# A change to a kernel

A Trainium2 kernel in Tile. Each change is traced through the code before it is run; then its result is given, and at the end why.

## The inputs

From the reference program:

~~~python
kernel_name = 'mk_macaron_d1_jaxref_r4_72aa84'
_drawn_inputs = setup_inputs
def setup_inputs(seed: int=0):
    np.random.seed(seed)
    _w = jnp.asarray
    def _L0_attn_setup():
        import jax, jax.numpy as jnp
        import numpy as np
        B, S, D = (2, 512, 512)
        N_HEADS, N_KV_HEADS = (16, 4)
        HEAD_DIM = D // N_HEADS
        def _apply_rope(xh, positions):
            Dh = xh.shape[-1]
            half = Dh // 2
            freqs = 1.0 / 10000.0 ** (jnp.arange(half, dtype=jnp.float32) / half)
            angles = positions[:, None].astype(jnp.float32) * freqs[None, :]
            cos, sin = (jnp.cos(angles), jnp.sin(angles))
            xp = xh.reshape(*xh.shape[:-1], half, 2)
            x0, x1 = (xp[..., 0], xp[..., 1])
            r0 = x0 * cos - x1 * sin
            r1 = x0 * sin + x1 * cos
            return jnp.stack([r0, r1], axis=-1).reshape(xh.shape)
        key = jax.random.key(seed)
        ks = jax.random.split(key, 5)
        x = jax.random.normal(ks[0], (B, S, D), dtype=jnp.float32)
        W_q = jax.random.normal(ks[1], (D, D), dtype=jnp.float32) * 0.02
        W_k = jax.random.normal(ks[2], (D, N_KV_HEADS * HEAD_DIM), dtype=jnp.float32) * 0.02
        W_v = jax.random.normal(ks[3], (D, N_KV_HEADS * HEAD_DIM), dtype=jnp.float32) * 0.02
        W_o = jax.random.normal(ks[4], (D, D), dtype=jnp.float32) * 0.02
        return {'x': x, 'W_q': W_q, 'W_k': W_k, 'W_v': W_v, 'W_o': W_o}
    _L0_attn_in = _L0_attn_setup()
    def _L0_ffn_setup():
        import jax, jax.numpy as jnp
        import numpy as np
        def _sparsify_2to4(h):
            B, S, I = h.shape
            g = h.reshape(B, S, I // 4, 4)
            a = jnp.abs(g)
            _, idx = jax.lax.top_k(a, 2)
            pos = jnp.arange(4)
            mask = (pos == idx[..., 0:1]) | (pos == idx[..., 1:2])
            return (g * mask.astype(g.dtype)).reshape(B, S, I)
        key = jax.random.key(seed)
        k1, k2, k3, k4 = jax.random.split(key, 4)
        B, S, H, I = (4, 512, 512, 2048)
        x = jax.random.normal(k1, (B, S, H), dtype=jnp.float32)
        w_gate = jax.random.normal(k2, (H, I), dtype=jnp.float32) / np.sqrt(H)
        w_up = jax.random.normal(k3, (H, I), dtype=jnp.float32) / np.sqrt(H)
        w_down = jax.random.normal(k4, (I, H), dtype=jnp.float32) / np.sqrt(I)
        return {'x': x, 'w_gate': w_gate, 'w_up': w_up, 'w_down': w_down}
    _L0_ffn_in = _L0_ffn_setup()
    _d = {'L0_attn_x': _L0_attn_in['x'], 'L0_attn_W_q': _L0_attn_in['W_q'], 'L0_attn_W_k': _L0_attn_in['W_k'], 'L0_attn_W_v': _L0_attn_in['W_v'], 'L0_attn_W_o': _L0_attn_in['W_o'], 'L0_ffn_w_gate': _L0_ffn_in['w_gate'], 'L0_ffn_w_up': _L0_ffn_in['w_up'], 'L0_ffn_w_down': _L0_ffn_in['w_down']}
    _x0 = _d['L0_attn_x']
    _d['L0_attn_x'] = jax.random.normal(jax.random.fold_in(jax.random.key(seed), 1), (8, 512, 512), dtype=_x0.dtype)
    del _x0
    return _d
def setup_inputs(seed=0):
    import zlib
    import numpy as np
    out = dict(_drawn_inputs(seed))
    spreads = {}
    factors = {'L0_attn_W_q': 8.0, 'L0_attn_W_k': 8.0, 'L0_attn_W_v': 5.002, 'L0_attn_W_o': 5.093}
    for name, (base, spread) in spreads.items():
        noise = np.random.default_rng([zlib.crc32(name.encode()), seed]).standard_normal(out[name].shape)
        drawn = base * np.exp(spread * noise) if base else spread * noise
        out[name] = jnp.asarray(drawn.astype(out[name].dtype))
    for name, factor in factors.items():
        out[name] = (out[name] * factor).astype(out[name].dtype)
    return out
~~~

## The kernel

This version passes the check below.

~~~python
import math
from contextlib import ExitStack
from functools import partial
import concourse.bass as bass
import concourse.tile as tile
from concourse import mybir
from concourse._compat import with_exitstack
from concourse.masks import make_identity
FP = mybir.dt.float32
BF = mybir.dt.bfloat16
AF = mybir.ActivationFunctionType
ALU = mybir.AluOpType
AX = mybir.AxisListType
PSUM = bass.MemoryType.PSUM
P = 128
N_HEADS, N_KV, HD = 16, 4, 32
EPS = 1e-5
SWAP = [i ^ 1 for i in range(32)]
@with_exitstack
def macaron_block(
    ctx: ExitStack,
    tc: tile.TileContext,
    x: bass.AP,
    w_gate: bass.AP,
    w_up: bass.AP,
    w_down: bass.AP,
    w_q: bass.AP,
    w_k: bass.AP,
    w_v: bass.AP,
    w_o: bass.AP,
    rope: bass.AP,
    out: bass.AP,
):
    nc = tc.nc
    B, S, D = x.shape
    ND = D // P
    NT = S // P
    NCH = w_gate.shape[0]
    KV = N_KV * HD
    HALF = S // 2
    const = ctx.enter_context(tc.tile_pool(name="const", bufs=1))
    dram = ctx.enter_context(tc.tile_pool(name="dram", bufs=1, space=bass.MemoryType.DRAM))
    xp = ctx.enter_context(tc.tile_pool(name="xp", bufs=1))
    xtp = ctx.enter_context(tc.tile_pool(name="xtp", bufs=2))
    hp = ctx.enter_context(tc.tile_pool(name="hp", bufs=3))
    ep = ctx.enter_context(tc.tile_pool(name="ep", bufs=2))
    wdp = ctx.enter_context(tc.tile_pool(name="wdp", bufs=3))
    sp = ctx.enter_context(tc.tile_pool(name="sp", bufs=1))
    wap = ctx.enter_context(tc.tile_pool(name="wap", bufs=1))
    qkvp = ctx.enter_context(tc.tile_pool(name="qkvp", bufs=1))
    pp = ctx.enter_context(tc.tile_pool(name="pp", bufs=2))
    work = ctx.enter_context(tc.tile_pool(name="work", bufs=4))
    small = ctx.enter_context(tc.tile_pool(name="small", bufs=3))
    ps_mm = ctx.enter_context(tc.tile_pool(name="ps_mm", bufs=3, space=PSUM))
    ps_sc = ctx.enter_context(tc.tile_pool(name="ps_sc", bufs=1, space=PSUM))
    ps_acc = ctx.enter_context(tc.tile_pool(name="ps_acc", bufs=1, space=PSUM))
    ident = const.tile([P, P], FP, name="ident")
    make_identity(nc, ident)
    identb = const.tile([P, P], BF, name="identb")
    nc.vector.tensor_copy(identb, ident)
    ones = const.tile([P, P], BF, name="ones")
    nc.vector.memset(ones, 1.0)
    ones32 = const.tile([P, HD], FP, name="ones32")
    nc.vector.memset(ones32, 1.0)
    minus_half = const.tile([P, 1], FP, name="minus_half")
    nc.vector.memset(minus_half, -0.5)
    tokens = []
    for b in range(B):
        between = [dram.tile([S, D], FP, name=f"x{i}_{b}") for i in (1, 2)]
        tokens.append([x[b], *between, out[b]])
    def load_x(b, i):
        xb = xp.tile([P, NT, D], FP, tag="x", name="x")
        for t in range(NT):
            nc.sync.dma_start(out=xb[:, t, :], in_=tokens[b][i][t * P : (t + 1) * P, :])
        return xb
    xs = {(0, 0): load_x(0, 0)}
    wg, wu = [], []
    for c in range(NCH):
        g = [const.tile([P, ND, P], FP, name=f"wg_{c}_{r}") for r in range(4)]
        u = [const.tile([P, ND, P], FP, name=f"wu_{c}_{r}") for r in range(4)]
        for r in range(4):
            nc.sync.dma_start(out=g[r], in_=w_gate[c, r])
            nc.sync.dma_start(out=u[r], in_=w_up[c, r])
        wg.append(g)
        wu.append(u)
    pieces = []
    for i in range(2):
        z = const.tile([P, NT, N_KV, HD], BF, name=f"z_{i}")
        nc.vector.memset(z, 0.0)
        pieces.append(z)
    n_copies = [0]
    def evacuate(dst, src):
        n_copies[0] += 1
        if n_copies[0] % 2:
            nc.scalar.copy(dst, src)
        else:
            nc.vector.tensor_copy(dst, src)
    def transposed(parts):
        kind = parts[0].dtype
        tr = ps_mm.tile([P, 4, P], kind, tag="mm", name="tr")
        for c, part in enumerate(parts):
            nc.tensor.transpose(tr[:, c, :], part, ident if kind == FP else identb)
        return tr
    def layernorm_t(xb, got, src=None):
        got["xT"] = xT = xtp.tile([P, ND, S], FP, tag="xT", name="xT")
        for t in range(NT):
            xn = work.tile([P, D], FP, tag="w", name="xn")
            if xb is None:
                nc.sync.dma_start(out=xn, in_=src[t * P : (t + 1) * P, :])
                xt = xn
            else:
                xt = xb[:, t, :]
            st = small.tile([P, 6], FP, tag="st", name="st")
            nc.vector.bn_stats(out=st, in_=xt)
            mv = small.tile([P, 2], FP, tag="mv", name="mv")
            nc.vector.bn_aggr(out=mv, in_=st)
            rs = small.tile([P, 3], FP, tag="rs", name="rs")
            va, r0, q = rs[:, 0:1], rs[:, 1:2], rs[:, 2:3]
            nc.gpsimd.tensor_scalar(va, mv[:, 1:2], EPS, None, ALU.add)
            nc.gpsimd.tensor_tensor(r0, va, minus_half, ALU.pow)
            for _ in range(2):
                nc.gpsimd.tensor_tensor(q, r0, r0, ALU.mult)
                nc.gpsimd.tensor_tensor(q, q, va, ALU.mult)
                nc.gpsimd.tensor_scalar(q, q, -0.5, 1.5, ALU.mult, ALU.add)
                nc.gpsimd.tensor_tensor(r0, r0, q, ALU.mult)
            nc.vector.tensor_scalar(xn, xt, mv[:, 0:1], r0, ALU.subtract, ALU.mult)
            yield 1
            tr = transposed([xn[:, c * P : (c + 1) * P] for c in range(ND)])
            evacuate(xT[:, :, t * P : (t + 1) * P], tr)
            yield 1
    def keep_two_of_four(h, sums=None, halves=(0, 1)):
        for half in halves:
            cols = slice(half * HALF, (half + 1) * HALF)
            hh = h[:, :, cols]
            a = sp.tile([P, 4, HALF], FP, tag="a", name="a")
            nc.scalar.activation(a, hh, AF.Abs)
            m = sp.tile([P, 8, HALF], BF, tag="m", name="m")
            g01, g23, g02, g13, g03, g12, s0, s1 = (m[:, i, :] for i in range(8))
            nc.vector.tensor_tensor(m[:, 0:2, :], a[:, 0:4:2, :], a[:, 1:4:2, :], ALU.is_ge)
            nc.vector.tensor_tensor(m[:, 2:4, :], a[:, 0:2, :], a[:, 2:4, :], ALU.is_ge)
            nc.vector.tensor_tensor(g03, a[:, 0, :], a[:, 3, :], ALU.is_ge)
            nc.vector.tensor_tensor(g12, a[:, 1, :], a[:, 2, :], ALU.is_ge)
            yield
            nc.vector.tensor_tensor(s0, g01, g02, ALU.add)
            nc.vector.tensor_tensor(s0, s0, g03, ALU.add)
            nc.vector.tensor_tensor(s1, g12, g13, ALU.add)
            nc.vector.tensor_tensor(s1, s1, g01, ALU.subtract)
            nc.vector.tensor_tensor(g02, g02, g12, ALU.add)
            nc.vector.tensor_tensor(g02, g23, g02, ALU.subtract)
            nc.vector.tensor_tensor(g03, g03, g13, ALU.add)
            nc.vector.tensor_tensor(g03, g03, g23, ALU.add)
            yield
            for r, (s, op, n) in enumerate(
                ((s0, ALU.is_ge, 2.0), (s1, ALU.is_ge, 1.0), (g02, ALU.is_ge, 0.0), (g03, ALU.is_le, 1.0))
            ):
                nc.vector.scalar_tensor_tensor(hh[:, r, :], s, n, hh[:, r, :], op, ALU.mult)
            if sums is not None:
                (h11, h21), (h12, h22) = ([h[:, i::2, :HALF], h[:, i::2, HALF:]] for i in range(2))
                if half == 0:
                    nc.gpsimd.tensor_tensor(sums[:, 2], h11, h12, ALU.add)
                else:
                    nc.gpsimd.tensor_tensor(sums[:, 1], h21, h22, ALU.add)
                    nc.gpsimd.tensor_tensor(sums[:, 0], h11, h22, ALU.add)
                    nc.gpsimd.tensor_tensor(h12, h12, h22, ALU.subtract)
                    nc.gpsimd.tensor_tensor(h21, h21, h11, ALU.subtract)
            yield
    sparsity = [iter(())]
    owed = []
    HD2 = D // 2
    PRODUCTS = (
        ("11", "12-22", ((0, 1, 1), (1, 1, 1))),
        ("11+12", "22", ((0, 0, -1), (0, 1, 1))),
        ("22", "21-11", ((0, 0, 1), (1, 0, 1))),
        ("21+22", "11", ((1, 0, 1), (1, 1, -1))),
        ("11+22", "11+22", ((0, 0, 1), (1, 1, 1))),
        ("12-22", "21+22", ((0, 0, 1),)),
        ("21-11", "11+12", ((1, 1, 1),)),
    )
    combined = {
        (g, name): dram.tile([P, 4, HD2], FP, name=f"wd_{g}_{i}")
        for g in range(NCH // 2)
        for i, name in enumerate(("11+22", "12-22", "21-11", "11+12", "21+22"))
    }
    def combine_down():
        for c in range(NCH):
            raw = pp.tile([P, 4, D], FP, tag="p", name="raw")
            nc.sync.dma_start(out=raw, in_=w_down[c])
            quarter = {f"{i + 1}{j + 1}": raw[:, i::2, j * HD2 : (j + 1) * HD2] for i in range(2) for j in range(2)}
            sums = wap.tile([P, 6, 2, HD2], FP, tag="wa", name="sums")
            for i, name in enumerate(("11+22", "12-22", "21-11", "11+12", "21+22")):
                op = ALU.add if name[2] == "+" else ALU.subtract
                nc.vector.tensor_tensor(sums[:, i], quarter[name[:2]], quarter[name[3:]], op)
                nc.sync.dma_start(out=combined[c // 2, name][:, c % 2 * 2 : c % 2 * 2 + 2, :], in_=sums[:, i])
            yield 1
    def down_weights(g, name):
        w = wdp.tile([P, 4, HD2], FP, tag="wd", name="wd")
        if (g, name) in combined:
            nc.sync.dma_start(out=w, in_=combined[g, name])
        else:
            i = int(name[0]) - 1
            for q in range(2):
                nc.sync.dma_start(
                    out=w[:, 2 * q : 2 * q + 2, :], in_=w_down[2 * g + q][:, i::2, i * HD2 : (i + 1) * HD2]
                )
        return w
    def ffn(b, final, last):
        xT = normed[b, final]["xT"]
        done = tokens[b][3 if final else 1]
        def store(xb, ts):
            for t in ts:
                nc.sync.dma_start(out=done[t * P : (t + 1) * P, :], in_=xb[:, t, :])
        def products(hs, g):
            operands = []
            def load():
                if len(operands) < len(PRODUCTS):
                    operands.append(down_weights(g, PRODUCTS[len(operands)][1]))
            def product(i):
                name, _, quarters = PRODUCTS[i]
                y = ps_mm.tile([P, 2, HD2], FP, tag="mm", name="y")
                for t in range(2):
                    for n in range(4):
                        h, e = hs[n // 2]
                        if name in ("11+22", "21+22", "11+12"):
                            part = e[:, ("11+22", "21+22", "11+12").index(name), n % 2, :]
                        else:
                            row, col = int(name[0]) - 1, int(name[1]) - 1
                            part = h[:, 2 * (n % 2) + col, row * HALF : (row + 1) * HALF]
                        nc.tensor.matmul(
                            out=y[:, t, :],
                            lhsT=part[:, t * P : (t + 1) * P],
                            rhs=operands[i][:, n, :],
                            start=(n == 0),
                            stop=(n == 3),
                        )
                load()
                xb = xs[b, final]
                for half, side, sign in quarters:
                    to = xb[:, 2 * half : 2 * half + 2, side * HD2 : (side + 1) * HD2]
                    nc.vector.scalar_tensor_tensor(to, y, 0.5 * sign, to, ALU.mult, ALU.add)
                if g == NCH // 2 - 1 and i >= 5:
                    store(xb, (0, 1) if i == 5 else (2, 3))
            for _ in range(3):
                load()
            return [partial(product, i) for i in range(len(PRODUCTS))]
        def down(h, w, c, t):
            xb = xs[b, final]
            y = ps_mm.tile([P, D], FP, tag="mm", name="y")
            for r in range(4):
                nc.tensor.matmul(
                    out=y, lhsT=h[:, r, t * P : (t + 1) * P], rhs=w[:, r, :], start=(r == 0), stop=(r == 3)
                )
            nc.vector.scalar_tensor_tensor(xb[:, t, :], y, 0.5, xb[:, t, :], ALU.mult, ALU.add)
            if c == NCH - 1:
                store(xb, (t,))
        def hidden(h, c, r, cols):
            n = cols.stop - cols.start
            gate = ps_mm.tile([P, n], FP, tag="mm", name="gate")
            up = ps_mm.tile([P, n], FP, tag="mm", name="up")
            for ps, w in ((gate, wg[c][r]), (up, wu[c][r])):
                for k in range(ND):
                    nc.tensor.matmul(
                        out=ps, lhsT=w[:, k, :], rhs=xT[:, k, cols], start=(k == 0), stop=(k == ND - 1)
                    )
                if ps is gate:
                    nc.scalar.activation(h[:, r, cols], gate, AF.Silu)
                else:
                    nc.vector.tensor_tensor(h[:, r, cols], h[:, r, cols], up, ALU.mult)
                yield n / S
        hs = []
        for c in range(NCH):
            plain = last and c >= NCH - 2
            parts = 2 if last and c == NCH - 1 else 1
            h = hp.tile([P, 4, S], FP, tag="h", name="h")
            if plain:
                w = pp.tile([P, 4, D], FP, tag="p", name="wd_plain")
                nc.sync.dma_start(out=w, in_=w_down[c])
                e = None
            else:
                e = ep.tile([P, 3, 2, HALF], FP, tag="e", name="e")
            for part in range(parts):
                cols = slice(part * S // parts, (part + 1) * S // parts)
                for r in range(4):
                    for groups in hidden(h, c, r, cols):
                        yield groups
                        next(sparsity[0], None)
                    if c % 2 == 0:
                        n = 0 if r == 0 else 2
                    elif part == 0 and r == 0:
                        n = 1
                    else:
                        n = 2 if part == parts - 1 and r in (1, 2) else 0
                    for y in owed[:n]:
                        y()
                        yield 1
                    del owed[:n]
                    if c == 1 and r == 1 and (b, final) not in xs:
                        xs[b, final] = load_x(b, 2 if final else 0)
                for _ in sparsity[0]:
                    pass
                sparsity[0] = keep_two_of_four(h, e, range(part * 2 // parts, (part + 1) * 2 // parts))
                next(sparsity[0])
            hs.append((h, e))
            if plain:
                owed.extend(partial(down, h, w, c, t) for t in range(NT))
            elif c % 2:
                owed.extend(products(hs[-2:], c // 2))
    def rotated(dst, ps, scale, cs):
        sw = work.tile([P, S], FP, tag="w", name="sw")
        nc.vector.stream_shuffle(sw, ps, SWAP)
        nc.vector.scalar_tensor_tensor(dst, ps, scale, cs[:, 0, :], ALU.mult, ALU.mult)
        nc.vector.scalar_tensor_tensor(sw, sw, scale, cs[:, 1, :], ALU.mult, ALU.mult)
        nc.vector.tensor_tensor(dst, dst, sw, ALU.add)
    def attention(b):
        wa = wap.tile([P, ND, D + 2 * KV], FP, tag="wa", name="wqkv")
        for src, at in ((w_k, D), (w_q, 0), (w_v, D + KV)):
            nc.sync.dma_start(
                out=wa[:, :, at : at + src.shape[1]], in_=src.rearrange("(c p) n -> p c n", p=P)
            )
        cs = pp.tile([P, 4, S], FP, tag="p", name="cs")
        nc.sync.dma_start(out=cs[:, :2, :], in_=rope.rearrange("a p s -> p a s"))
        got = {}
        yield from layernorm_t(None, got, tokens[b][1])
        xT = got["xT"]
        qT = qkvp.tile([P, ND, S], FP, tag="qT", name="qT")
        kT = qkvp.tile([P, S], FP, tag="kT", name="kT")
        v = qkvp.tile([P, NT, KV], FP, tag="v", name="v")
        def projected(dst, at, scale):
            ps = ps_mm.tile([P, S], FP, tag="mm", name="proj")
            for k in range(ND):
                nc.tensor.matmul(
                    out=ps, lhsT=wa[:, k, at : at + P], rhs=xT[:, k, :], start=(k == 0), stop=(k == ND - 1)
                )
            rotated(dst, ps, scale, cs)
        projected(kT, D, 1.0)
        yield 2
        for c in range(ND):
            projected(qT[:, c, :], c * P, 1.0 / math.sqrt(HD))
            yield 2
        vps = ps_mm.tile([P, NT, KV], FP, tag="mm", name="vps")
        for t in range(NT):
            for k in range(ND):
                nc.tensor.matmul(
                    out=vps[:, t, :],
                    lhsT=xT[:, k, t * P : (t + 1) * P],
                    rhs=wa[:, k, D + KV : D + 2 * KV],
                    start=(k == 0),
                    stop=(k == ND - 1),
                )
        nc.scalar.copy(v, vps)
        yield 2
        heads = [slice(kv * HD, (kv + 1) * HD) for kv in range(N_KV)]
        def scores(c, t, nm):
            sc = ps_sc.tile([P, N_KV, S], FP, tag="sc", name="sc")
            for kv, rows in enumerate(heads):
                nc.tensor.matmul(
                    out=sc[:, kv, :], lhsT=qT[rows, c, t * P : (t + 1) * P], rhs=kT[rows, :], start=True, stop=True
                )
            nc.vector.tensor_reduce(nm[:, t, :], sc, AX.X, ALU.max, negate=True)
        def in_pieces(c, nm):
            z = pieces[c % 2]
            nc.vector.tensor_copy(z[:, :, :, 0], nm)
            for i in (1, 2):
                nc.vector.tensor_tensor(nm, nm, z[:, :, :, i - 1], ALU.subtract)
                nc.vector.tensor_copy(z[:, :, :, i], nm)
        def pieces_by_row(c):
            tr = transposed([pieces[c % 2][:, t, :, :].rearrange("p h d -> p (h d)") for t in range(NT)])
            mT = small.tile([P, S], BF, tag="mT", name="mT", bufs=2)
            evacuate(mT, tr.rearrange("p t q -> p (t q)"))
            return mT
        def exponentials(c, t, mT):
            st = ps_sc.tile([P, N_KV, S], FP, tag="sc", name="st")
            for kv, rows in enumerate(heads):
                nc.tensor.matmul(
                    out=st[:, kv, :], lhsT=kT[rows, t * P : (t + 1) * P], rhs=qT[rows, c, :], start=True, stop=False
                )
            for kv in range(N_KV):
                rows = slice(kv * HD, kv * HD + 3)
                nc.tensor.matmul(out=st[:, kv, :], lhsT=ones[rows, :], rhs=mT[rows, :], start=False, stop=True)
            p = pp.tile([P, N_KV, S], FP, tag="p", name="p")
            nc.scalar.activation(p, st, AF.Exp)
            return p
        def weighted(t, ops, p, before):
            for kv, rows in enumerate(heads):
                nc.tensor.matmul(
                    out=ops[rows, :], lhsT=v[:, t, rows], rhs=p[:, kv, :], start=(t == 0), stop=(t == NT - 1)
                )
            if before is not None:
                nc.gpsimd.tensor_tensor(p, p, before, ALU.add)
        def divided(c, ops, p):
            den = ps_mm.tile([P, S], FP, tag="mm", name="den")
            for kv, rows in enumerate(heads):
                nc.tensor.matmul(out=den[rows, :], lhsT=ones32, rhs=p[:, kv, :], start=True, stop=True)
            rT = work.tile([P, S], FP, tag="w", name="rT")
            nc.vector.reciprocal(rT, den)
            nc.vector.tensor_tensor(qT[:, c, :], ops, rT, ALU.mult)
        def maxima():
            return small.tile([P, NT, N_KV], FP, tag="nm", name="nm")
        nm = maxima()
        for t in range(NT):
            scores(0, t, nm)
            yield 4
        in_pieces(0, nm)
        yield 4
        mT = pieces_by_row(0)
        last = None
        for c in range(ND):
            ops = None
            nm = maxima()
            p = before = None
            for t in range(NT):
                if t == 1 and last is not None:
                    divided(*last)
                    last = None
                if t:
                    if t == 1:
                        ops = ps_acc.tile([P, S], FP, tag="acc", name="ops")
                    weighted(t - 1, ops, p, before)
                if c + 1 < ND:
                    scores(c + 1, t, nm)
                yield 4
                before, p = p, exponentials(c, t, mT)
                yield 4
            weighted(NT - 1, ops, p, before)
            if c + 1 < ND:
                in_pieces(c + 1, nm)
                yield 4
                mT = pieces_by_row(c + 1)
            else:
                yield 4
            last = (c, ops, p)
        yield 4
        divided(*last)
        wo = wap.tile([P, ND, D + 2 * KV], FP, tag="wa", name="wo")
        nc.sync.dma_start(out=wo[:, :, :D], in_=w_o.rearrange("(c p) n -> p c n", p=P))
        for t in range(NT):
            xt = work.tile([P, D], FP, tag="w", name="xt")
            nc.sync.dma_start(out=xt, in_=tokens[b][1][t * P : (t + 1) * P, :])
            y = ps_mm.tile([P, D], FP, tag="mm", name="y")
            for k in range(ND):
                nc.tensor.matmul(
                    out=y, lhsT=qT[:, k, t * P : (t + 1) * P], rhs=wo[:, k, :D], start=(k == 0), stop=(k == ND - 1)
                )
            nc.vector.tensor_tensor(xt, y, xt, ALU.add)
            nc.sync.dma_start(out=tokens[b][2][t * P : (t + 1) * P, :], in_=xt)
            yield 2
    normed = {(b, i): {} for b in range(B) for i in range(2)}
    blocks = [(0, 0), (1, 0)]
    for b in range(2, B):
        blocks += [(b, 0), (b - 2, 1)]
    blocks += [(B - 2, 1), (B - 1, 1)]
    WIDTH = 8 * NCH + 7 * NCH // 2
    ATTENTION = 2 * NT + 2 * (ND + 2) + 4 * NT + 4 + ND * (8 * NT + 4) + 4 + 2 * NT
    def normalised(b, i):
        return layernorm_t(None, normed[b, i], tokens[b][2 * i])
    def place(b, i):
        return WIDTH * blocks.index((b, i))
    sides = []
    for b, i in blocks[1:]:
        sides.append((place(b, i) - 11, place(b, i) - 2, 2 * NT, partial(normalised, b, i)))
    at = 0
    for b in range(B):
        left = place(B - 1, 1) - 12 - at
        first = max(at, place(b, 0) + WIDTH + 19)
        if first % WIDTH > 26:
            first += WIDTH - first % WIDTH
        last = min(place(b, 1) - 12, max(at + left / (B - b), first + 1.4 * WIDTH))
        sides.append((first, last, ATTENTION, partial(attention, b)))
        at = last
    sides.append((8, 30, NCH, combine_down))
    sides.sort(key=lambda s: s[0])
    for _ in layernorm_t(xs[0, 0], normed[0, 0]):
        pass
    n, running = 7.0, []
    for b, i in blocks:
        for groups in ffn(b, i, (b, i) == blocks[-1]):
            n += groups
            while sides and sides[0][0] <= n:
                first, last, weight, stage = sides.pop(0)
                running.append([first, last, weight, stage(), 0.0])
            for side in list(running):
                first, last, weight, stage, done = side
                due = weight * min(1.0, (n - first) / (last - first))
                while side[4] < due:
                    step = next(stage, None)
                    if step is None:
                        running.remove(side)
                        break
                    side[4] += step
    for i, y in enumerate(owed):
        for _ in sparsity[0] if i == 2 else ():
            pass
        y()
def _rope_tables(seq):
    import numpy as np
    half = HD // 2
    freqs = np.float32(1.0) / np.float32(10000.0) ** (np.arange(half, dtype=np.float32) / np.float32(half))
    angles = np.arange(seq, dtype=np.float32)[None, :] * np.repeat(freqs, 2)[:, None]
    sign = np.where(np.arange(HD) % 2 == 0, np.float32(-1), np.float32(1))[:, None]
    tables = np.stack([np.cos(angles), sign * np.sin(angles)])
    return np.ascontiguousarray(np.tile(tables, (1, P // HD, 1)).astype(np.float32))
def kernel(**inputs):
    import numpy as np
    import concourse.bacc as bacc
    from concourse.bass_utils import run_bass_kernel_spmd
    def given(name):
        return np.asarray(inputs[name])
    x = given("L0_attn_x")
    B, S, D = x.shape
    def by_groups(w):
        ff = w.shape[1]
        w = w.reshape(D // P, P, ff // (4 * P), P, 4)
        return w.transpose(2, 4, 1, 0, 3)
    w_down = given("L0_ffn_w_down")
    laid_out = {
        "x": x,
        "w_gate": by_groups(given("L0_ffn_w_gate")),
        "w_up": by_groups(given("L0_ffn_w_up")),
        "w_down": w_down.reshape(w_down.shape[0] // (4 * P), P, 4, D),
        "w_q": given("L0_attn_W_q"),
        "w_k": given("L0_attn_W_k"),
        "w_v": given("L0_attn_W_v"),
        "w_o": given("L0_attn_W_o"),
        "rope": _rope_tables(S),
    }
    nc = bacc.Bacc("TRN2", target_bir_lowering=False, num_devices=1)
    arrays, args = {}, []
    for name, a in laid_out.items():
        a = np.ascontiguousarray(a)
        arrays[f"in_{name}"] = a
        args.append(nc.dram_tensor(f"in_{name}", a.shape, mybir.dt.from_np(a.dtype), kind="ExternalInput").ap())
    args.append(nc.dram_tensor("out_0", (B, S, D), FP, kind="ExternalOutput").ap())
    with tile.TileContext(nc) as tc:
        macaron_block(tc, *args)
    r = run_bass_kernel_spmd(nc, [arrays], core_ids=[0])
    return r.results[0]["out_0"]
~~~

## The check

Each version is built for the chip and then run in the instruction-level simulator with its race detector on. The run must end, and the outputs must be finite and agree with the reference within bounds. A version can fail by a data race, a semaphore race, a deadlock, NaN or inf, wrong values, a read of memory that it has not written, or a refusal by the build. The simulator fills memory that was never written with NaN and refuses most reads of bytes that still belong to an earlier tile. Tile gives a tile its slot at its first write; tiles of one tag take their slots in the order in which the code first writes them, while other ready work may be reordered; a deadlock over slots is found when the kernel is built.

## Change 1, to the kernel above

~~~diff
--- before.py
+++ after.py
@@ -49,21 +49,13 @@
     wap = ctx.enter_context(tc.tile_pool(name="wap", bufs=1))
     qkvp = ctx.enter_context(tc.tile_pool(name="qkvp", bufs=1))
     pp = ctx.enter_context(tc.tile_pool(name="pp", bufs=2))
-    work = ctx.enter_context(tc.tile_pool(name="work", bufs=4))
-    small = ctx.enter_context(tc.tile_pool(name="small", bufs=3))
+    xnp = ctx.enter_context(tc.tile_pool(name="xnp", bufs=4))
+    work = ctx.enter_context(tc.tile_pool(name="work", bufs=2))
+    small = ctx.enter_context(tc.tile_pool(name="small", bufs=4))
     ps_mm = ctx.enter_context(tc.tile_pool(name="ps_mm", bufs=3, space=PSUM))
     ps_sc = ctx.enter_context(tc.tile_pool(name="ps_sc", bufs=1, space=PSUM))
     ps_acc = ctx.enter_context(tc.tile_pool(name="ps_acc", bufs=1, space=PSUM))
-    ident = const.tile([P, P], FP, name="ident")
-    make_identity(nc, ident)
-    identb = const.tile([P, P], BF, name="identb")
-    nc.vector.tensor_copy(identb, ident)
-    ones = const.tile([P, P], BF, name="ones")
-    nc.vector.memset(ones, 1.0)
-    ones32 = const.tile([P, HD], FP, name="ones32")
-    nc.vector.memset(ones32, 1.0)
-    minus_half = const.tile([P, 1], FP, name="minus_half")
-    nc.vector.memset(minus_half, -0.5)
+    ctx.enter_context(tc.manual_schedule())
     tokens = []
     for b in range(B):
         between = [dram.tile([S, D], FP, name=f"x{i}_{b}") for i in (1, 2)]
@@ -83,39 +75,44 @@
             nc.sync.dma_start(out=u[r], in_=w_up[c, r])
         wg.append(g)
         wu.append(u)
+    ident = const.tile([P, P], FP, name="ident")
+    make_identity(nc, ident)
+    minus_half = const.tile([P, 1], FP, name="minus_half")
+    nc.vector.memset(minus_half, -0.5)
+    ones = const.tile([P, P], BF, name="ones")
+    nc.vector.memset(ones, 1.0)
+    ones32 = const.tile([P, HD], FP, name="ones32")
+    nc.vector.memset(ones32, 1.0)
+    dummy = const.tile([P, 1], FP, name="dummy")
+    nc.vector.memset(dummy, 0.0)
     pieces = []
     for i in range(2):
         z = const.tile([P, NT, N_KV, HD], BF, name=f"z_{i}")
         nc.vector.memset(z, 0.0)
         pieces.append(z)
-    n_copies = [0]
-    def evacuate(dst, src):
-        n_copies[0] += 1
-        if n_copies[0] % 2:
-            nc.scalar.copy(dst, src)
-        else:
-            nc.vector.tensor_copy(dst, src)
+    identb = const.tile([P, P], BF, name="identb")
+    def function(f):
+        nc.scalar.activation(dummy, dummy, f)
     def transposed(parts):
         kind = parts[0].dtype
         tr = ps_mm.tile([P, 4, P], kind, tag="mm", name="tr")
         for c, part in enumerate(parts):
             nc.tensor.transpose(tr[:, c, :], part, ident if kind == FP else identb)
         return tr
-    def layernorm_t(xb, got, src=None):
+    def layernorm_t(got, src=None, xb=None):
         got["xT"] = xT = xtp.tile([P, ND, S], FP, tag="xT", name="xT")
+        xn, scale, shift = [], [], []
         for t in range(NT):
-            xn = work.tile([P, D], FP, tag="w", name="xn")
+            xn.append(xnp.tile([P, D], FP, tag="xn", name="xn"))
             if xb is None:
-                nc.sync.dma_start(out=xn, in_=src[t * P : (t + 1) * P, :])
-                xt = xn
-            else:
-                xt = xb[:, t, :]
+                nc.sync.dma_start(out=xn[t], in_=src[t * P : (t + 1) * P, :])
+        def moments(t):
             st = small.tile([P, 6], FP, tag="st", name="st")
-            nc.vector.bn_stats(out=st, in_=xt)
+            nc.vector.bn_stats(out=st, in_=xn[t] if xb is None else xb[:, t, :])
             mv = small.tile([P, 2], FP, tag="mv", name="mv")
             nc.vector.bn_aggr(out=mv, in_=st)
-            rs = small.tile([P, 3], FP, tag="rs", name="rs")
-            va, r0, q = rs[:, 0:1], rs[:, 1:2], rs[:, 2:3]
+            rs = small.tile([P, 4], FP, tag="rs", name="rs")
+            va, r0, q, nb = rs[:, 0:1], rs[:, 1:2], rs[:, 2:3], rs[:, 3:4]
             nc.gpsimd.tensor_scalar(va, mv[:, 1:2], EPS, None, ALU.add)
             nc.gpsimd.tensor_tensor(r0, va, minus_half, ALU.pow)
             for _ in range(2):
@@ -123,37 +120,80 @@
                 nc.gpsimd.tensor_tensor(q, q, va, ALU.mult)
                 nc.gpsimd.tensor_scalar(q, q, -0.5, 1.5, ALU.mult, ALU.add)
                 nc.gpsimd.tensor_tensor(r0, r0, q, ALU.mult)
-            nc.vector.tensor_scalar(xn, xt, mv[:, 0:1], r0, ALU.subtract, ALU.mult)
-            yield 1
-            tr = transposed([xn[:, c * P : (c + 1) * P] for c in range(ND)])
-            evacuate(xT[:, :, t * P : (t + 1) * P], tr)
-            yield 1
+            nc.gpsimd.tensor_tensor(nb, mv[:, 0:1], r0, ALU.mult)
+            nc.gpsimd.tensor_scalar(nb, nb, -1.0, None, ALU.mult)
+            scale.append(r0)
+            shift.append(nb)
+        def normalise(t):
+            nc.scalar.activation(
+                xn[t], xn[t] if xb is None else xb[:, t, :], AF.Identity, bias=shift[t], scale=scale[t]
+            )
+        def turn(t):
+            tr = transposed([xn[t][:, c * P : (c + 1) * P] for c in range(ND)])
+            if t % 2 and xb is not None:
+                nc.vector.tensor_copy(xT[:, :, t * P : (t + 1) * P], tr)
+            else:
+                nc.scalar.copy(xT[:, :, t * P : (t + 1) * P], tr)
+        if xb is None:
+            yield 2
+            yield 2
+            for pair in range(3):
+                if pair:
+                    normalise(2 * pair - 2)
+                    normalise(2 * pair - 1)
+                if pair < 2:
+                    moments(2 * pair)
+                    moments(2 * pair + 1)
+                yield 1
+                if pair:
+                    turn(2 * pair - 2)
+                    turn(2 * pair - 1)
+                    if pair == 2:
+                        yield 2
+        else:
+            for t in range(NT):
+                moments(t)
+            for t in range(NT):
+                normalise(t)
+                turn(t)
+    thin = {"steps": iter(()), "halves": 2}
     def keep_two_of_four(h, sums=None, halves=(0, 1)):
+        thin["halves"] = halves[0]
+        def magnitudes(half):
+            a = sp.tile([P, 4, HALF], FP, tag="a", name="a")
+            nc.scalar.activation(a, h[:, :, half * HALF : (half + 1) * HALF], AF.Abs)
+            return a
+        a = magnitudes(halves[0])
         for half in halves:
-            cols = slice(half * HALF, (half + 1) * HALF)
-            hh = h[:, :, cols]
-            a = sp.tile([P, 4, HALF], FP, tag="a", name="a")
-            nc.scalar.activation(a, hh, AF.Abs)
+            hh = h[:, :, half * HALF : (half + 1) * HALF]
+            yield
             m = sp.tile([P, 8, HALF], BF, tag="m", name="m")
             g01, g23, g02, g13, g03, g12, s0, s1 = (m[:, i, :] for i in range(8))
             nc.vector.tensor_tensor(m[:, 0:2, :], a[:, 0:4:2, :], a[:, 1:4:2, :], ALU.is_ge)
+            yield
             nc.vector.tensor_tensor(m[:, 2:4, :], a[:, 0:2, :], a[:, 2:4, :], ALU.is_ge)
+            yield
             nc.vector.tensor_tensor(g03, a[:, 0, :], a[:, 3, :], ALU.is_ge)
             nc.vector.tensor_tensor(g12, a[:, 1, :], a[:, 2, :], ALU.is_ge)
+            if half != halves[-1]:
+                a = magnitudes(half + 1)
             yield
             nc.vector.tensor_tensor(s0, g01, g02, ALU.add)
+            nc.vector.tensor_tensor(s1, g12, g13, ALU.add)
             nc.vector.tensor_tensor(s0, s0, g03, ALU.add)
-            nc.vector.tensor_tensor(s1, g12, g13, ALU.add)
             nc.vector.tensor_tensor(s1, s1, g01, ALU.subtract)
+            yield
             nc.vector.tensor_tensor(g02, g02, g12, ALU.add)
+            nc.vector.tensor_tensor(g03, g03, g13, ALU.add)
             nc.vector.tensor_tensor(g02, g23, g02, ALU.subtract)
-            nc.vector.tensor_tensor(g03, g03, g13, ALU.add)
             nc.vector.tensor_tensor(g03, g03, g23, ALU.add)
             yield
             for r, (s, op, n) in enumerate(
                 ((s0, ALU.is_ge, 2.0), (s1, ALU.is_ge, 1.0), (g02, ALU.is_ge, 0.0), (g03, ALU.is_le, 1.0))
             ):
                 nc.vector.scalar_tensor_tensor(hh[:, r, :], s, n, hh[:, r, :], op, ALU.mult)
+                if r == 1:
+                    yield
             if sums is not None:
                 (h11, h21), (h12, h22) = ([h[:, i::2, :HALF], h[:, i::2, HALF:]] for i in range(2))
                 if half == 0:
@@ -163,8 +203,13 @@
                     nc.gpsimd.tensor_tensor(sums[:, 0], h11, h22, ALU.add)
                     nc.gpsimd.tensor_tensor(h12, h12, h22, ALU.subtract)
                     nc.gpsimd.tensor_tensor(h21, h21, h11, ALU.subtract)
-            yield
-    sparsity = [iter(())]
+            thin["halves"] = half + 1
+    def advance(steps):
+        for _ in range(steps):
+            next(thin["steps"], None)
+    def need(halves):
+        while thin["halves"] < halves and next(thin["steps"], "end") != "end":
+            pass
     owed = []
     HD2 = D // 2
     PRODUCTS = (
@@ -176,18 +221,21 @@
         ("12-22", "21+22", ((0, 0, 1),)),
         ("21-11", "11+12", ((1, 1, 1),)),
     )
+    SUMS = ("11+22", "12-22", "21-11", "11+12", "21+22")
     combined = {
         (g, name): dram.tile([P, 4, HD2], FP, name=f"wd_{g}_{i}")
         for g in range(NCH // 2)
-        for i, name in enumerate(("11+22", "12-22", "21-11", "11+12", "21+22"))
+        for i, name in enumerate(SUMS)
     }
     def combine_down():
         for c in range(NCH):
             raw = pp.tile([P, 4, D], FP, tag="p", name="raw")
             nc.sync.dma_start(out=raw, in_=w_down[c])
+            yield 2
+            yield 2
             quarter = {f"{i + 1}{j + 1}": raw[:, i::2, j * HD2 : (j + 1) * HD2] for i in range(2) for j in range(2)}
             sums = wap.tile([P, 6, 2, HD2], FP, tag="wa", name="sums")
-            for i, name in enumerate(("11+22", "12-22", "21-11", "11+12", "21+22")):
+            for i, name in enumerate(SUMS):
                 op = ALU.add if name[2] == "+" else ALU.subtract
                 nc.vector.tensor_tensor(sums[:, i], quarter[name[:2]], quarter[name[3:]], op)
                 nc.sync.dma_start(out=combined[c // 2, name][:, c % 2 * 2 : c % 2 * 2 + 2, :], in_=sums[:, i])
@@ -241,7 +289,7 @@
                     store(xb, (0, 1) if i == 5 else (2, 3))
             for _ in range(3):
                 load()
-            return [partial(product, i) for i in range(len(PRODUCTS))]
+            return [(1 if i < 2 else 2, partial(product, i)) for i in range(len(PRODUCTS))]
         def down(h, w, c, t):
             xb = xs[b, final]
             y = ps_mm.tile([P, D], FP, tag="mm", name="y")
@@ -280,36 +328,25 @@
             for part in range(parts):
                 cols = slice(part * S // parts, (part + 1) * S // parts)
                 for r in range(4):
-                    for groups in hidden(h, c, r, cols):
-                        yield groups
-                        next(sparsity[0], None)
-                    if c % 2 == 0:
-                        n = 0 if r == 0 else 2
-                    elif part == 0 and r == 0:
-                        n = 1
-                    else:
-                        n = 2 if part == parts - 1 and r in (1, 2) else 0
-                    for y in owed[:n]:
-                        y()
-                        yield 1
-                    del owed[:n]
-                    if c == 1 and r == 1 and (b, final) not in xs:
-                        xs[b, final] = load_x(b, 2 if final else 0)
-                for _ in sparsity[0]:
-                    pass
-                sparsity[0] = keep_two_of_four(h, e, range(part * 2 // parts, (part + 1) * 2 // parts))
-                next(sparsity[0])
+                    yield from hidden(h, c, r, cols)
+                    if part == parts - 1:
+                        n = (0, 2, 2, 3)[r] if c % 2 == 0 else (0, 2, 2, 0)[r]
+                        for halves, y in owed[:n]:
+                            need(halves)
+                            y()
+                            yield 1
+                        del owed[:n]
+                if c == 0 and (b, final) not in xs:
+                    xs[b, final] = load_x(b, 2 if final else 0)
+                advance(20)
+                thin["steps"] = keep_two_of_four(h, e, range(part * 2 // parts, (part + 1) * 2 // parts))
+                advance(1)
             hs.append((h, e))
             if plain:
-                owed.extend(partial(down, h, w, c, t) for t in range(NT))
+                owed.extend((1 + t // 2, partial(down, h, w, c, t)) for t in range(NT))
             elif c % 2:
                 owed.extend(products(hs[-2:], c // 2))
-    def rotated(dst, ps, scale, cs):
-        sw = work.tile([P, S], FP, tag="w", name="sw")
-        nc.vector.stream_shuffle(sw, ps, SWAP)
-        nc.vector.scalar_tensor_tensor(dst, ps, scale, cs[:, 0, :], ALU.mult, ALU.mult)
-        nc.vector.scalar_tensor_tensor(sw, sw, scale, cs[:, 1, :], ALU.mult, ALU.mult)
-        nc.vector.tensor_tensor(dst, dst, sw, ALU.add)
+    heads = [slice(kv * HD, (kv + 1) * HD) for kv in range(N_KV)]
     def attention(b):
         wa = wap.tile([P, ND, D + 2 * KV], FP, tag="wa", name="wqkv")
         for src, at in ((w_k, D), (w_q, 0), (w_v, D + KV)):
@@ -319,7 +356,7 @@
         cs = pp.tile([P, 4, S], FP, tag="p", name="cs")
         nc.sync.dma_start(out=cs[:, :2, :], in_=rope.rearrange("a p s -> p a s"))
         got = {}
-        yield from layernorm_t(None, got, tokens[b][1])
+        yield from layernorm_t(got, tokens[b][1])
         xT = got["xT"]
         qT = qkvp.tile([P, ND, S], FP, tag="qT", name="qT")
         kT = qkvp.tile([P, S], FP, tag="kT", name="kT")
@@ -330,12 +367,16 @@
                 nc.tensor.matmul(
                     out=ps, lhsT=wa[:, k, at : at + P], rhs=xT[:, k, :], start=(k == 0), stop=(k == ND - 1)
                 )
-            rotated(dst, ps, scale, cs)
+            sw = work.tile([P, S], FP, tag="w", name="sw")
+            nc.vector.stream_shuffle(sw, ps, SWAP)
+            nc.vector.scalar_tensor_tensor(dst, ps, scale, cs[:, 0, :], ALU.mult, ALU.mult)
+            nc.vector.scalar_tensor_tensor(sw, sw, scale, cs[:, 1, :], ALU.mult, ALU.mult)
+            nc.vector.tensor_tensor(dst, dst, sw, ALU.add)
         projected(kT, D, 1.0)
-        yield 2
         for c in range(ND):
             projected(qT[:, c, :], c * P, 1.0 / math.sqrt(HD))
-            yield 2
+            if c % 2 == 0:
+                yield 1
         vps = ps_mm.tile([P, NT, KV], FP, tag="mm", name="vps")
         for t in range(NT):
             for k in range(ND):
@@ -347,8 +388,9 @@
                     stop=(k == ND - 1),
                 )
         nc.scalar.copy(v, vps)
-        yield 2
-        heads = [slice(kv * HD, (kv + 1) * HD) for kv in range(N_KV)]
+        wo = wap.tile([P, ND, D + 2 * KV], FP, tag="wa", name="wo")
+        nc.sync.dma_start(out=wo[:, :, :D], in_=w_o.rearrange("(c p) n -> p c n", p=P))
+        yield 1
         def scores(c, t, nm):
             sc = ps_sc.tile([P, N_KV, S], FP, tag="sc", name="sc")
             for kv, rows in enumerate(heads):
@@ -365,7 +407,7 @@
         def pieces_by_row(c):
             tr = transposed([pieces[c % 2][:, t, :, :].rearrange("p h d -> p (h d)") for t in range(NT)])
             mT = small.tile([P, S], BF, tag="mT", name="mT", bufs=2)
-            evacuate(mT, tr.rearrange("p t q -> p (t q)"))
+            nc.scalar.copy(mT, tr.rearrange("p t q -> p (t q)"))
             return mT
         def exponentials(c, t, mT):
             st = ps_sc.tile([P, N_KV, S], FP, tag="sc", name="st")
@@ -377,64 +419,67 @@
                 rows = slice(kv * HD, kv * HD + 3)
                 nc.tensor.matmul(out=st[:, kv, :], lhsT=ones[rows, :], rhs=mT[rows, :], start=False, stop=True)
             p = pp.tile([P, N_KV, S], FP, tag="p", name="p")
+            function(AF.Exp)
             nc.scalar.activation(p, st, AF.Exp)
+            function(AF.Silu)
             return p
-        def weighted(t, ops, p, before):
+        def weighted(t, ops, p):
             for kv, rows in enumerate(heads):
                 nc.tensor.matmul(
                     out=ops[rows, :], lhsT=v[:, t, rows], rhs=p[:, kv, :], start=(t == 0), stop=(t == NT - 1)
                 )
+        def summed(p, before):
             if before is not None:
-                nc.gpsimd.tensor_tensor(p, p, before, ALU.add)
+                nc.vector.tensor_tensor(p, p, before, ALU.add)
         def divided(c, ops, p):
             den = ps_mm.tile([P, S], FP, tag="mm", name="den")
             for kv, rows in enumerate(heads):
                 nc.tensor.matmul(out=den[rows, :], lhsT=ones32, rhs=p[:, kv, :], start=True, stop=True)
             rT = work.tile([P, S], FP, tag="w", name="rT")
-            nc.vector.reciprocal(rT, den)
+            nc.scalar.activation(rT, den, AF.Ln)
+            nc.scalar.activation(rT, rT, AF.Exp, scale=-1.0)
+            function(AF.Silu)
             nc.vector.tensor_tensor(qT[:, c, :], ops, rT, ALU.mult)
         def maxima():
             return small.tile([P, NT, N_KV], FP, tag="nm", name="nm")
         nm = maxima()
         for t in range(NT):
             scores(0, t, nm)
-            yield 4
+            yield 1
         in_pieces(0, nm)
-        yield 4
-        mT = pieces_by_row(0)
+        yield 1
         last = None
         for c in range(ND):
-            ops = None
+            mT = pieces_by_row(c)
             nm = maxima()
             p = before = None
             for t in range(NT):
-                if t == 1 and last is not None:
-                    divided(*last)
-                    last = None
                 if t:
                     if t == 1:
                         ops = ps_acc.tile([P, S], FP, tag="acc", name="ops")
-                    weighted(t - 1, ops, p, before)
+                    weighted(t - 1, ops, p)
                 if c + 1 < ND:
                     scores(c + 1, t, nm)
-                yield 4
+                if t:
+                    summed(p, before)
+                elif last is not None:
+                    divided(*last)
+                yield 0 if t else 1
                 before, p = p, exponentials(c, t, mT)
-                yield 4
-            weighted(NT - 1, ops, p, before)
+                yield 2
+            weighted(NT - 1, ops, p)
             if c + 1 < ND:
                 in_pieces(c + 1, nm)
-                yield 4
-                mT = pieces_by_row(c + 1)
-            else:
-                yield 4
+            summed(p, before)
             last = (c, ops, p)
-        yield 4
+            yield 0
+        xts = []
+        for t in range(NT):
+            xts.append(xnp.tile([P, D], FP, tag="xn", name="xt"))
+            nc.sync.dma_start(out=xts[t], in_=tokens[b][1][t * P : (t + 1) * P, :])
         divided(*last)
-        wo = wap.tile([P, ND, D + 2 * KV], FP, tag="wa", name="wo")
-        nc.sync.dma_start(out=wo[:, :, :D], in_=w_o.rearrange("(c p) n -> p c n", p=P))
-        for t in range(NT):
-            xt = work.tile([P, D], FP, tag="w", name="xt")
-            nc.sync.dma_start(out=xt, in_=tokens[b][1][t * P : (t + 1) * P, :])
+        yield 2
+        for t, xt in enumerate(xts):
             y = ps_mm.tile([P, D], FP, tag="mm", name="y")
             for k in range(ND):
                 nc.tensor.matmul(
@@ -442,53 +487,53 @@
                 )
             nc.vector.tensor_tensor(xt, y, xt, ALU.add)
             nc.sync.dma_start(out=tokens[b][2][t * P : (t + 1) * P, :], in_=xt)
-            yield 2
+            if t % 2:
+                yield 1
     normed = {(b, i): {} for b in range(B) for i in range(2)}
     blocks = [(0, 0), (1, 0)]
     for b in range(2, B):
         blocks += [(b, 0), (b - 2, 1)]
     blocks += [(B - 2, 1), (B - 1, 1)]
     WIDTH = 8 * NCH + 7 * NCH // 2
-    ATTENTION = 2 * NT + 2 * (ND + 2) + 4 * NT + 4 + ND * (8 * NT + 4) + 4 + 2 * NT
-    def normalised(b, i):
-        return layernorm_t(None, normed[b, i], tokens[b][2 * i])
+    NORM = 6
+    ATTENTION = NORM + 3 + NT + 1 + ND * (2 * NT + 1) + 1 + 2
     def place(b, i):
         return WIDTH * blocks.index((b, i))
-    sides = []
+    sides = [(9, 25, 3 * NCH, combine_down)]
     for b, i in blocks[1:]:
-        sides.append((place(b, i) - 11, place(b, i) - 2, 2 * NT, partial(normalised, b, i)))
+        sides.append((place(b, i) - 12, place(b, i) - 2, NORM, partial(layernorm_t, normed[b, i], tokens[b][2 * i])))
     at = 0
     for b in range(B):
-        left = place(B - 1, 1) - 12 - at
-        first = max(at, place(b, 0) + WIDTH + 19)
+        left = place(B - 1, 1) - 13 - at
+        first = max(at, place(b, 0) + WIDTH + 17)
         if first % WIDTH > 26:
             first += WIDTH - first % WIDTH
-        last = min(place(b, 1) - 12, max(at + left / (B - b), first + 1.4 * WIDTH))
+        last = min(place(b, 1) - 13, max(at + left / (B - b), first + 1.4 * WIDTH))
+        assert last - first > ATTENTION
         sides.append((first, last, ATTENTION, partial(attention, b)))
         at = last
-    sides.append((8, 30, NCH, combine_down))
     sides.sort(key=lambda s: s[0])
-    for _ in layernorm_t(xs[0, 0], normed[0, 0]):
+    for _ in layernorm_t(normed[0, 0], xb=xs[0, 0]):
         pass
+    nc.scalar.copy(identb, ident)
     n, running = 7.0, []
     for b, i in blocks:
         for groups in ffn(b, i, (b, i) == blocks[-1]):
             n += groups
             while sides and sides[0][0] <= n:
-                first, last, weight, stage = sides.pop(0)
-                running.append([first, last, weight, stage(), 0.0])
+                first, last, steps, stage = sides.pop(0)
+                running.append([first, last, steps, stage(), 0])
+            steps = 2
             for side in list(running):
-                first, last, weight, stage, done = side
-                due = weight * min(1.0, (n - first) / (last - first))
-                while side[4] < due:
-                    step = next(stage, None)
-                    if step is None:
+                if side[4] < side[2] * min(1.0, (n - side[0]) / (side[1] - side[0])):
+                    side[4] += 1
+                    steps = min(steps, next(side[3]))
+                    if side[4] == side[2]:
+                        assert next(side[3], None) is None
                         running.remove(side)
-                        break
-                    side[4] += step
-    for i, y in enumerate(owed):
-        for _ in sparsity[0] if i == 2 else ():
-            pass
+            advance(steps)
+    for halves, y in owed:
+        need(halves)
         y()
 def _rope_tables(seq):
     import numpy as np
~~~

### Trace

1. The hunks in order.
 - Pools: new `xnp` (4 slots), `work` 4→2, `small` 3→4, and `tc.manual_schedule()`.
 - Constants move after the weight loads; `dummy` is new; `identb` is filled later by ScalarE.
 - `layernorm_t`: four `xn` tiles loaded at once, scale and shift on GpSimd, Identity activation, six yields.
 - Sparsity: `thin`, `need`, `advance`; `magnitudes` writes `a` earlier.
 - `combine_down`: three yields per chunk.
 - `ffn`: owed products carry a number of halves.
 - `attention`: rotation inlined, `wo` loaded early, sums on VectorE, Ln/Exp for the reciprocal, `xts` taken from tag `xn`.
 - Driver: one step per side per trip, new windows and counts.

2. Space. Per partition, const is 64 KiB of gate and up weights plus about 3.3 KiB. The rest is xp 8, xtp 16, hp 24, ep 12, wdp 12, sp 8, wap 12, qkvp 12, pp 16, xnp 8, work 4 and small about 3. The total is about 202.5 KiB against the roughly 208 KiB usable that the Trainium skill's SBUF page gives. PSUM is 3 + 4 + 1 = 8 banks. Both fit.

3. Is `identb` read before it is written? `nc.scalar.copy(identb, ident)` stands before the driver loop, and its first reader is `pieces_by_row` inside attention. `dummy` is memset before `function` reads it. In block (0,0) the moments write `rs` in full before the activations read `shift[t]` and `scale[t]`. With `small` at 4, the four `rs` tiles of one norm stay alive together.

4. Operands. `tensor_tensor(nb, mv[:, 0:1], r0, ALU.mult)` on GpSimd touches SBUF only. `nc.scalar.activation(rT, den, AF.Ln)` reads PSUM from ScalarE, which is allowed, and `den` is a positive sum. `exp(-ln(den))` equals the reciprocal to ScalarE's fit accuracy. The p sum on VectorE has two SBUF inputs starting at partition 0.

5. Sparsity counts. A full thinning of two halves has six segments between yields per half, so about 13 `next` calls; `advance(20)` before the next thinning exhausts it. `need(halves)` runs it until `thin["halves"]` reaches the number. In products, numbers 0 and 1 ("11" and "11+12") need row 1 only, half 0, and carry 1; the rest carry 2. `sums[:, 2]`, which "11+12" reads, is written at half 0. Before half 1 overwrites `h12` and `h21`, product 0 reads `h11` alone. Values hold.

6. `wap` has one slot: `wo` is first written after the `vps` matmuls, the last readers of `wa`, all of them earlier in the code. `combine_down` occupies 9 to 25, ahead of the first attention at 63.

7. Numbers for the driver. NCH = 4, WIDTH = 46, NORM = 6, ATTENTION = 6+3+4+1+36+1+2 = 53. `hidden` yields 1 each, as does each owed product, so n rises by 1 per trip (halves only in the final chunk). The norm of block k runs from 46k−12 to 46k−2. Attention windows:
 - b=0: first 63, last min(125, 127.4) = 125.
 - b=1: first 125, 125 % 46 = 33 > 26, so 138; last = 125 + 552/7 = 203.857.
 - b=2: 203.857 to 282.714.
 - b=3: first 282.714 (remainder 6.7, kept), last = min(401, 361.571) = 361.571.
 - b=4: 361.571 % 46 = 39.57, so first becomes 368.
 All asserts of last − first > 53 hold for these.

8. Tag `xn` is shared by the norm's `xn` and attention's `xt`, four slots in all. Can the end of an attention meet a norm? For b=0 the end at 125 precedes the norm at 126. For b=3 the end, 361.571, lies inside the norm of block k=8, (5,0), with window 356 to 366. That pair has to be run by hand.

9. Attention b=3 is due 53·(n−282.714)/78.857:
 - n=356: due 49.26, step 50 done. The norm is appended, due 0.
 - n=357: due 49.93, attention rests. Norm due 0.6, step 1: four `nc.sync.dma_start(out=xn[t], ...)` take all four `xn` slots.
 - n=358: due 50.60, step 51: `xts.append(xnp.tile(...))` and four DMA loads of `xt`, then `divided`. Norm due 1.2, step 2, which emits nothing.
 - n=359: due 51.27, step 52: `y` matmuls, `nc.vector.tensor_tensor(xt, y, xt, ALU.add)` for t=0,1, and their stores. Norm due 1.8, rests.
 - n=360: due 51.94, rests. Norm due 2.4, step 3: `moments(0)`, `moments(1)`, the first readers of the new `xn`.
 - n=361: step 53 of attention. Norm step 5, with `turn(0)`, the last reader of `xn[0]`, comes at n=363.

10. Who frees a slot for the first `xt`? The four holders are the norm's `xn` tiles (any older ones are finished), and each is freed only after its `turn`. `turn(0)` needs `normalise(0)`, which needs `rs` and so `bn_stats` of `moments(0)` on VectorE. On VectorE that `bn_stats` stands behind the step-52 `tensor_tensor` on `xt`, which waits for the `xt` load, which waits for the slot. The cycle is closed: `xt` load → `turn(0)` → `moments(0)` → the addition → `xt` load.

11. Could reordering open it? The old code left the order to the scheduler, where ready `bn_stats` could pass the blocked addition. The change enters `tc.manual_schedule()` around all of this, whose body is not printed; its name and the hand-interleaving mean that code order is kept. The skill states that VectorE's queue is strict FIFO, so nothing passes on the chip either.

12. Weighing. Values, operands and space closed. The shared tag `xn` gives a cycle certain under fixed code order, independent of timing: eight live tiles on four slots, with the releases emitted after their waiters. It would surface when the build allocates slots, ahead of any simulated result. The remaining doubt is how manual scheduling treats code order. The forecast is a deadlock.

Verdict before the run: it deadlocks (chance of passing: 12 in 100).

### Result

The version deadlocked.

~~~text
DeadlockException: Deadlock detected!
Tile xt_8108 (needed by I-8109, InstDMACopy from kernel.py::479) is waiting for a slot of tag 'xn' of pool 'xnp' (bufs=4); all of that tag's slots are held by xn_8089, xn_8091, xn_8093, xn_8095.
Tile gate_8198 (needed by I-8200, InstMatmult from kernel.py::309) is waiting for a slot of tag 'mm' of pool 'ps_mm' (bufs=3); all of that tag's slots are held by y_8136, y_8143, y_8150.
If the tiles on a line above must be live at the same time, raise bufs= for their tag or give some of them another tag.
  line 577, in kernel: with tile.TileContext(nc) as tc:
~~~

## Trying a fix

Steps 9 and 10 of the trace found it: `xt_8108` needs a slot of tag `xn`, and `xn_8089`, `xn_8091`, `xn_8093` and `xn_8095` hold all four. The three `y` tiles that keep `gate_8198` waiting are likely downstream. A repair must take `xt` off that tag.

~~~diff
--- before.py
+++ after.py
@@ -474,11 +474,11 @@
             last = (c, ops, p)
             yield 0
-        xts = []
+        xts = pp.tile([P, NT, D], FP, tag="p", name="xts")
         for t in range(NT):
-            xts.append(xnp.tile([P, D], FP, tag="xn", name="xt"))
-            nc.sync.dma_start(out=xts[t], in_=tokens[b][1][t * P : (t + 1) * P, :])
+            nc.sync.dma_start(out=xts[:, t, :], in_=tokens[b][1][t * P : (t + 1) * P, :])
         divided(*last)
         yield 2
-        for t, xt in enumerate(xts):
+        for t in range(NT):
+            xt = xts[:, t, :]
             y = ps_mm.tile([P, D], FP, tag="mm", name="y")
             for k in range(ND):
~~~

The last `summed` has already released `before`, so one of the two `p` slots is free beside the `p` that `divided` reads. One [P, NT, D] tile is 8 KiB, exactly that slot, and adds no space. The next `cs` comes after step 53, and `wd_plain` after the last attention. The remaining attention norms end before residue 34, where block norms begin. The risk left is a fault in the later code or the Ln/Exp values that the deadlock hid. Chance of passing: 77 in 100.

The patched version produced NaN or inf.

~~~text
NonfiniteError: dt.float32@dummy_203_set:[[1, 128], [1, 1]]_acted has 128 nonfinite elements, 100%
~~~

### A second try, on top of the first

The first fault is gone: the build passed, and another that the deadlock hid now shows. `dummy_203` is nonfinite in all 128 elements. `function` reads and writes the same tile, `nc.scalar.activation(dummy, dummy, f)`, so each call acts on the last result. From 0.0, the pairs of Exp and Silu in `exponentials` give 1, 0.73, 2.08, 1.85, 6.33, 6.32 and about 557. The Silu in `divided` leaves 557 as it is, and the fifth Exp, at c = 1 and t = 0, passes the fp32 limit near exp(88.7). The change added this line. The repair here is to give every call a fixed finite input; `minus_half` is such a tile of the same shape and is never rewritten. No other printed activation feeds its own result back from call to call.

~~~diff
--- before.py
+++ after.py
@@ -93,5 +93,5 @@
     identb = const.tile([P, P], BF, name="identb")
     def function(f):
-        nc.scalar.activation(dummy, dummy, f)
+        nc.scalar.activation(dummy, minus_half, f)
     def transposed(parts):
         kind = parts[0].dtype
~~~

With -0.5 as input, Exp gives about 0.61 and Silu about -0.19 on every call, so `dummy` stays finite, and nothing else reads it. The dummy calls and their order stay. `minus_half` is memset before the first call and only read afterwards. The check stopped in the first attention, before any comparison with the reference, so the values of the Ln/Exp reciprocal and the later windows are still untested; `den` is a positive sum of ordinary size, so they should hold. Chance of passing: 82 in 100.

The patched version passed the check.

The last run confirms both mends together: the slot cycle and the growth of `dummy` are gone, and the outputs agree. The first hunk alone did not pass, the second was not run alone, and the patched version was not run on a chip. The patch cures both faults. It gives up only separate `xt` tiles: their loads now wait for the slot of `before`. "A repair must take `xt` off that tag" in the first try is too strong: another place for the first mend is the driver, ending each attention window before the next norm's, though that was not run.

## Why change 1 failed

A tile needs a free slot of its tag, and under a fixed instruction order the release that frees one for it must not depend, directly or through the order of an engine's instructions, on an instruction that waits for that slot. The rule comes from the check's text and the first message.

Before the change `xn` and `xt` also shared a tag, `"w"`, but each norm tile was acquired just before its own `bn_stats`, and `tc.manual_schedule()` was absent.

The second fault has its own rule, from the code and the second message: an activation called repeatedly on its own output is an iteration, and under this check its values must stay finite even where no result uses them. Before the change there was no `dummy` and no `function`. The overflow sits in `dummy` alone, which no output reads, so the printed code carries it into no result. Only the check for finite values objects there. The fixed input stops the overflow, but it changes no output.

On a chip. The build stops while the instructions are being ordered, so no program exists and nothing reaches a chip.

The trace in hindsight. The forecast of a deadlock was right, by the real cause. Steps 9 and 10 decided it, and their trip numbers 357, 358, 359, 360 and 363 recount correctly.

The trace missed the second fault. Step 3 asked only whether `dummy` is written before `function` reads it, not what repeated calls make of it, so "Values, operands and space closed" in step 12 is false.

Step 5 is false in "six segments between yields per half, so about 13 `next` calls". Each half has seven yields, so two halves have 14 and exhausting them takes 15 calls; `advance(20)` still covers them.

Step 11 rested on the unprinted body of `tc.manual_schedule()`. The result settles that doubt as far as this cycle goes: no reordering opened it. Step 10 did not follow the cycle on to the `mm` slots.

To carry over. Where the instruction order is fixed, run the interleaving by hand wherever two stages that share a tag overlap. Check that whenever a tile waits for a slot, some holder of that tag can be released without anything that waits for the tile. Where an instruction reads and writes the same tile on every call, follow its values over several calls, even if nothing uses them.
